# A change to a kernel

A Trainium2 kernel in raw Bass. Each change is traced through the code before it is run; then its result is given, and at the end why.

## The inputs

The reference program's inputs, by name, type and shape:

~~~text
x: float32 [64, 32, 256]
cond_2048: float32 [64, 256]
L0_cond_ada_w: float32 [256, 1536]
L0_cond_ada_b: float32 [1536]
L0_cond_qkv_w: float32 [256, 6144]
L0_cond_qkv_b: float32 [6144]
L0_cond_out_w: float32 [2048, 256]
L0_cond_out_b: float32 [256]
L0_cond_ffn_w1: float32 [256, 1024]
L0_cond_ffn_b1: float32 [1024]
L0_cond_ffn_w2: float32 [1024, 256]
L0_cond_ffn_b2: float32 [256]
L1_cond_W_ih: float32 [256, 768]
L1_cond_W_hh: float32 [256, 768]
L1_cond_b_ih: float32 [768]
L1_cond_b_hh: float32 [768]
L2_cond_rms_weight: float32 [256]
L2_cond_Wk: float32 [256, 256]
L2_cond_Wo: float32 [256, 256]
L2_cond_ln_gamma: float32 [256]
L2_cond_ln_beta: float32 [256]
L3_cond_coupling: float32 [256, 256]
L3_cond_bias: float32 [256]
~~~

## The kernel

This version passes the check below. Parts that the changes do not touch are left out, as marked.

~~~python
import numpy as np
import concourse.bass as bass
from concourse import mybir
F32 = mybir.dt.float32
F32R = mybir.dt.float32r
BF16 = mybir.dt.bfloat16
ACT = mybir.ActivationFunctionType
ALU = mybir.AluOpType
AX = mybir.AxisListType
P = 128
B, T, D = 64, 32, 256
KC = D // P
TOK = B * T
NG = 4
GT = TOK // NG
GB = B // NG
NT = GT // P
BT = P // T
HEADS, DH = 16, 128
NU = 4
HU = HEADS // NU
INNER = HEADS * DH
MLP = 4 * D
MC = MLP // P
# ... lines 25 to 43 left out
for _name, _n in (("ada_b", 12), ("qkv_b", 48), ("out_b", 2), ("ffn_b1", 8), ("ffn_b2", 2), ("b_ih", 6),
                  ("b_hh", 6), ("rms_w", 2), ("ln_gamma", 2), ("ln_beta", 2), ("l3_bias", 2)):
    VEC[_name] = _at
    _at += _n
# ... lines 48 to 59 stand in the diff
           "z_h1", "zc_n1", "h1")
GRU_ACT = ("r0", "z0", "zc0", "n0", "r1", "zc1", "z1", "n1")
GI_STEPS = (4, 9, 13, 18, 22, 27, 31, 36)
RK_ACT = ("V5", "th1a", "th1b", "sq1", "V4", "th2a", "th2b", "sq2", "th3a", "th3b", "sq3", "Da", "Db", "th4a", "th4b",
# ... lines 64 to 75 left out
LOG_EXP, EXP_TANH = "natural_log_exp_and_others", "exp_and_others"
# ... lines 77 to 83 left out
def build(nc, xT, cond, ada_w, qkv_w, out_w, ffn_w1, ffn_w2, w_ih, w_hh, wk, wo, coup, vecs, out):
    from contextlib import ExitStack
    ctx = ExitStack()
    base = (nc.sbuf_base + 127) // 128 * 128
    end = nc.sbuf_usable_end
    KB = 1024
# ... lines 90 to 99 left out
    with ctx:
        x_all, ada, vec, cnd, ones, eps_t, gb, idle, ones_r, perm = row(
            base, ("x_all", [P, KC, TOK], F32), ("ada", [P, 12, B], F32), ("vec", [P, NVEC], F32),
            ("cnd", [P, KC, B], F32), ("ones", [P, P], F32),
            ("eps_t", [P, 8], F32), ("gb", [P, 8], F32), ("idle", [P, P], BF16), ("ones_r", [P, P], F32R))
        W_hi, W_lo, a_w = row(perm, ("W_hi", [P, NU, KC, 3, HU * DH], F32R), ("W_lo", [P, NU, KC, 3, HU * DH], F32R))
        (wo_hi, wo_lo, stage, rs, x_hi0, x_lo0, x_hi1, x_lo1, qk, V, Pr, BD, o_hi, o_lo, mx, sm, a_end) = row(
            a_w, ("wo_hi", [P, HEADS, D], F32R), ("wo_lo", [P, HEADS, D], F32R), ("stage", [P, 3, HU * DH], F32),
            ("rs", [P, GT], F32),
            ("x_hi0", [P, KC, GT], F32R), ("x_lo0", [P, KC, GT], F32R),
            ("x_hi1", [P, KC, GT], F32R), ("x_lo1", [P, KC, GT], F32R),
            ("qk", [P, 2, 2, GT], F32), ("V", [P, NT, HU * DH], F32), ("Pr", [P, NT * HU, T], F32),
            ("BD", [P, NT * HU, P], F32), ("o_hi", [P, 2, GT], F32R), ("o_lo", [P, 2, GT], F32R),
            ("mx", [P, NT * HU], F32), ("sm", [P, NT * HU], F32))
# ... lines 114 to 116 left out
        x_hi, x_lo, xc, sq = (x_hi0, x_hi1), (x_lo0, x_lo1), (xc0, xc1), (sq0, sq1)
        q_off = perm + 2 * 48 * KB + 32 * KB + 6 * KB + 4 * KB * 2 + 2 * KB + 8 * KB
        early, early_end = place("early", [P, 3, HU * DH], F32, x_off + 8 * KB)
        assert early_end <= x_end
        ada_sb, _ = place("ada_sb", [P, KC, 6 * D], F32, q_off)
        (f1_raw, f2_raw, f1_hi, f1_lo, g_hi, f2_hi, f2_lo, m_hi0, m_lo0, g_lo, m_hi1, m_lo1, f_w) = row(
            perm, ("f1_raw", [P, KC, MLP], F32), ("f2_raw", [P, MC, D], F32),
            ("f1_hi", [P, KC, MLP], F32R), ("f1_lo", [P, KC, MLP], F32R), ("g_hi", [P, MC, GT], F32R),
            ("f2_hi", [P, MC, D], F32R), ("f2_lo", [P, MC, D], F32R),
# ... lines 126 to 130 left out
        (xorig, fc, fsq, frs, gel, ysc, ih_raw, hh, ih_hi, ih_lo, wk_sb, wo_sb, cp, blk, blk_part, f_end) = row(
            xtb_end, ("xorig", [P, KC, TOK], F32), ("fc", [P, KC, GT], F32),
            ("fsq", [P, KC, GT], F32), ("frs", [P, GT], F32), ("gel", [P, 2, GT], F32), ("ysc", [P, KC, GT], F32),
            ("ih_raw", [P, KC, 3 * D], F32), ("hh", [P, KC, 3 * D], F32),
            ("ih_hi", [P, KC, 3 * D], F32R), ("ih_lo", [P, KC, 3 * D], F32R),
            ("wk_sb", [P, KC, D], F32), ("wo_sb", [P, KC, D], F32), ("cp", [P, KC, D], F32),
# ... lines 137 to 148 left out
        (wqr, wo_c, wo_m, s_mx, s_rs, att, awo_sb, blk_old, s_end) = row(
            perm + 80 * KB, ("wqr", [P, KC, P], F32), ("wo_c", [P, KC, D], F32), ("wo_m", [P, KC], F32), ("s_mx", [P, 2, B], F32),
# ... lines 151 to 158 left out
        cpc, ident, db, off = row(off, ("cpc", [P, KC, D], F32), ("ident", [P, P], F32), ("db", [P, 8], F32))
        assert off <= xtb_end + 24 * KB
        ps = ctx.enter_context(nc.psum_tensor("ps", [P, 8, 512], F32))
        PJ = (0, 1)
        SB = 2
        OB = (3, 4)
        YB = (5, 6)
        TB = 7
        UP = (PJ[0], PJ[1], SB)
        ACC = (OB, YB, OB, PJ)
        def up_bank(k):
            return UP[k % 3] if k < MC * (NG - 1) else (*YB, SB)[k % 3]
        RK_PSUM = (("t3", 0, 0), ("U2", 0, 1), ("s1", 0, 2), ("s2", 0, 3),
                   ("s3", 0, 2), ("s4", 0, 3), ("qsq", 1, 0), ("V5", 6, 0))
        for n, bank, slot in RK_PSUM:
            rk[n] = ps[:, bank, KC * B * slot:KC * B * (slot + 1)].rearrange("p (c b) -> p c b", b=B)
        RK_BANK = ((SB, OB[0]), (OB[1], YB[0]))
        R_BANK, Z_BANK, N_BANK = (SB, OB[0]), (OB[1], YB[0]), (YB[1], TB)
# ... lines 177 to 183 stand in the diff
        ld_w = [sem(f"ld_w{i}") for i in range(2)]
        ld_ffn = [sem(f"ld_ffn{i}") for i in range(2)]
        ld_stage, ld_late, ld_early = sem("ld_stage"), sem("ld_late"), sem("ld_early")
        hi0, mod0, ld_ada2 = sem("hi0"), sem("mod0"), sem("ld_ada2")
        cen0, sqr0, x0_lo, w_lo0, w_lo1, w_v = (sem(n) for n in ("cen0", "sqr0", "x0_lo", "w_lo0", "w_lo1", "w_v"))
        consts, ada_mm, ada_dn, w_hi0, pool_w = (sem(n) for n in (
            "consts", "ada_mm", "ada_dn", "w_hi0", "pool_w"))
        ln_pe, ln_dve, ln_act, ln_pool, x1_hi, x1_lo = (sem(n) for n in (
# ... lines 192 to 199 stand in the diff
        l2_pe, l2_dve, l2_act, l2_pool, m_hi_s, m_lo_s, fw_1, fw_2 = (sem(n) for n in (
            "l2_pe", "l2_dve", "l2_act", "l2_pool", "m_hi_s", "m_lo_s", "fw_1", "fw_2"))
        l2_mod, acc_done, ld_xo, xo_done, new_rows, y_old_hi, y_old, gb_done = (sem(n) for n in (
            "l2_mod", "acc_done", "ld_xo", "xo_done", "new_rows", "y_old_hi", "y_old", "gb_done"))
        up_done, gel_done, glo_done, down_done, fgate, ffn_out = (sem(n) for n in (
            "up_done", "gel_done", "glo_done", "down_done", "fgate", "ffn_out"))
        iw_hi, iw_lo, y0_hi, y0_lo, y_part, y_split, gi_mm, gi_act = (sem(n) for n in (
            "iw_hi", "iw_lo", "y0_hi", "y0_lo", "y_part", "y_split", "gi_mm", "gi_act"))
        h0, gru_pe, gru_act, gru_dve, gru_out = (sem(n) for n in ("h0", "gru_pe", "gru_act", "gru_dve", "gru_out"))
        p_pe, p_dve, p_act, p_keys, p_mean, p_cen, p_y, p_sq, p_var, p_dev, p_norm, p_beta, p_fin, blk_done, blk7, p_y1, p_awo, p_late, p_mul1, p_pair = (
            sem(n) for n in ("p_pe", "p_dve", "p_act", "p_keys", "p_mean", "p_cen", "p_y", "p_sq", "p_var", "p_dev",
                             "p_norm", "p_beta", "p_fin", "blk_done", "blk7", "p_y1", "p_awo", "p_late", "p_mul1", "p_pair"))
        rk_pe, rk_act, rk_dve, rk_pool, rk0, db_done, id_ones, id_done, stored = (sem(n) for n in (
            "rk_pe", "rk_act", "rk_dve", "rk_pool", "rk0", "db_done", "id_ones", "id_done", "stored"))
        rk_th0, rk_first = sem("rk_th0"), sem("rk_first")
        last_row = sem("last_row")
        def col(name, i):
            return vec[:, VEC[name] + i:VEC[name] + i + 1]
        def ada_rows(which, g, c=None):
            lo = 2 * which
            bs = bass.ds(g * GB, GB) if not isinstance(g, int) else slice(g * GB, g * GB + GB)
            if c is not None:
                return ada[:, lo + c, bs].unsqueeze(2).to_broadcast([P, GB, T])
            return ada[:, lo:lo + 2, bs].unsqueeze(3).to_broadcast([P, KC, GB, T])
        def group(tile, g, c=None):
            ts = bass.ds(g * GT, GT) if not isinstance(g, int) else slice(g * GT, g * GT + GT)
# ... lines 226 to 232 left out
        def gate2(g, c, n):
            return ada[:, 2 * GATE2 + c, g * GB:g * GB + GB].unsqueeze(2).to_broadcast([P, GB, n])
        def batch_part(tile, c, lo, hi):
            return tile[:, c, 0:GT].rearrange("p (t b) -> p t b", b=B)[:, :, lo:hi]
        def quarter(tile, j, c=None):
            rows = tile[:, :, 8 * j:8 * j + 8, :]
            return rows.rearrange("p c t b -> p c (t b)") if c is None else rows[:, c].rearrange("p t b -> p (t b)")
        def by_row(tile, j):
            return tile[:, 8 * j:8 * j + 8, :].rearrange("p t b -> p (t b)").unsqueeze(1).to_broadcast([P, KC, GT])
# ... lines 242 to 248 left out
        def _(sp):
            def flat(tile):
                return tile[:, :, :].rearrange("p a b -> p (a b)")
            first = ADA_FIRST * P
            sp.dma_start(x_all[:, :, 0:GT], xT[:, :, 0:GT]).then_inc(ld_x0, 16)
            sp.dma_start(cnd[:, :, :], cond).then_inc(ld_v, 16)
# ... lines 255 to 262 stand in the diff
            for u in range(1, NU + 1):
                for kc in range(u == 1, KC if u < NU else 0):
                    if n == 1:
                        sp.wait_ge(w_lo1, 1)
                        sp.wait_ge(w_v, 2)
                    else:
                        sp.wait_ge(pool_w, 2 * n)
                    sp.dma_start(flat(stage), qkv_w[u, :, kc, :]).then_inc(ld_stage, 16)
                    n += 1
                sp.wait_ge(pool_w, 2 * n)
                sp.dma_start(stage[:, 0:2, :].rearrange("p a b -> p (a b)"),
                             out_w[:, HU * (u - 1) * D:HU * u * D]).then_inc(ld_stage, 16)
                n += 1
            n = NU * (NG - 1) + 1
            sp.wait_ge(proj_done, 12 * n)
            sp.dma_start(f1_raw[:, :, :], ffn_w1).then_inc(ld_ffn[0], 16)
            sp.wait_ge(proj_done, 12 * (n + 1))
            sp.dma_start(f2_raw[:, :, :], ffn_w2).then_inc(ld_ffn[1], 16)
            sp.wait_ge(out_done, 1 + HEADS * NG)
            sp.dma_start(xorig[:, :, :], xT).then_inc(ld_xo, 16)
            sp.wait_ge(gate_done, 1 + len(GATE) * NG)
            sp.dma_start(ih_raw[:, :, :], w_ih).then_inc(ld_late, 16)
            sp.dma_start(hh[:, :, :], w_hh).then_inc(ld_late, 16)
            sp.dma_start(wk_sb[:, :, :], wk).then_inc(ld_late, 16)
            sp.dma_start(wo_sb[:, :, :], wo).then_inc(ld_late, 16)
            sp.dma_start(cp[:, :, :], coup).then_inc(ld_late, 16)
            for i, (lo, hi) in enumerate(((0, 8), (8, 16), (16, 24), (24, T - 1))):
                sp.wait_ge(rk_pool, rk_pool_count(hi, "store"))
                sp.dma_start(out[:, :, lo:hi, :], xtb[:, :, lo:hi, :]).then_inc(stored, 16)
            sp.wait_ge(last_row, 1)
            sp.dma_start(out[:, :, T - 1:T, :], xtb[:, :, T - 1:T, :]).then_inc(stored, 16)
            sp.wait_ge(stored, 80)
        @block.tensor
        def _(pe):
            start_counts(pe, "pe")
            def three(out_, pairs, first=True, last=True):
                n = 3 * len(pairs)
                i = 0
                for lh, ll, rh, rl in pairs:
                    for lhsT, rhs in ((lh, rh), (ll, rh), (lh, rl)):
                        r = pe.matmul(out_, lhsT, rhs, start=first and i == 0, stop=last and i == n - 1)
                        i += 1
                return r
            def stat(src, s):
                for c in range(KC):
                    r = pe.matmul(ps[:, TB, :], ones[:, :], src[c], start=c == 0, stop=c == KC - 1)
                r.then_inc(s, 1)
            def stat_of_sum(src, s):
                pe.wait_ge(ones_done, 1)
# ... lines 312 to 346 stand in the diff
                if p == 0:
                    if u == 0:
                        pe.wait_ge(*((x1_lo, ng + 1) if n else (x0_lo, 1)))
                        pe.wait_ge(w_lo0, 1)
# ... lines 351 to 357 left out
                xh, xl = x_hi[ng % 2], x_lo[ng % 2]
                if kind == "v":
                    ts = slice(i * P, i * P + P)
                    r = three(o, [(xh[:, c, ts], xl[:, c, ts], W_hi[:, u, c, 2, :], W_lo[:, u, c, 2, :])
                                  for c in range(KC)])
                else:
                    t, hs = "qk".index(kind), slice(i * DH, i * DH + DH)
                    tiles = [(W_hi[:, u, c, t, hs], W_lo[:, u, c, t, hs], xh[:, c, :], xl[:, c, :]) for c in range(KC)]
                    if n == 0 and p == 0:
                        for j in range(2):
                            three(ps[:, PJ[j], :], [(W_hi[:, u, 0, j, hs], W_lo[:, u, 0, j, hs], xh[:, 0, :], xl[:, 0, :])], last=False)
                        pe.wait_ge(x1_lo, 1)
                        pe.wait_ge(w_lo1, 1)
                        r = three(o, tiles[1:], first=False)
                    elif n == 0 and p == 1:
                        r = three(o, tiles[1:], first=False)
# ... lines 374 to 376 left out
            def scores(n, h):
# ... lines 378 to 381 left out
                for i in range(NT):
                    for j in range(BT):
                        t = slice(i * P + j * T, i * P + j * T + T)
                        r = pe.matmul(ps[j * T:j * T + T, SB, (i * HU + h) * T:(i * HU + h) * T + T],
                                      qk[:, 0, h % 2, t], qk[:, 1, h % 2, t], start=True, stop=True)
                r.then_inc(scores_done, 1)
            def pv(U, h):
# ... lines 389 to 393 left out
                for i in range(NT):
                    r = pe.matmul(ps[:, OB[h % 2], i * P:i * P + P], V[:, i, h * DH:h * DH + DH],
                                  BD[:, i * HU + h, :], start=True, stop=True)
                r.then_inc(pv_done, 1)
            def head_sum(U, u, h, g):
# ... lines 399 to 403 left out
                k = HU * u + h
                for c in range(KC):
                    cs = slice(c * P, c * P + P)
                    r = three(ps[:, YB[c], :], [(wo_hi[:, k, cs], wo_lo[:, k, cs], o_hi[:, h % 2, :], o_lo[:, h % 2, :])],
                              first=k == 0, last=k == HEADS - 1)
# ... lines 409 to 419 left out
            def idle_matmuls(n):
                for _ in range(n):
                    pe.matmul(ps[:, PJ[0], 0:P], idle[:, :], idle[:, :], start=True, stop=True)
            pe.wait_ge(idle_done, 1)
# ... lines 424 to 430 left out
            pe.wait_ge(ld_ada2, 16)
# ... lines 432 to 461 left out
            def l2_mean(g):
                pe.wait_ge(x_sum, SUMS1 + g + 1)
                pe.wait_ge(*((l2_act, 2 * g) if g else (ln_act, 2 * NG)))
                stat_of_sum(fsq_r if g else x_hi[0], l2_pe)
            def l2_var(g):
                pe.wait_ge(sq_sum, SUMS1 + g + 1)
                stat_of_sum(fsq_r if g else x_hi[0], l2_pe)
            def up(k):
# ... lines 470 to 472 left out
                if k == 0:
                    pe.wait_ge(fw_1, 2)
                    pe.wait_ge(act_evac, 6 * NU * NG)
                    pe.wait_ge(dve_evac, 6 * NU * NG)
# ... lines 477 to 483 left out
            def down(k):
# ... lines 485 to 495 left out
                for c in range(KC):
                    cs = slice(c * P, c * P + P)
                    r = three(ps[:, ACC[g][c], :], [(f2_hi[:, m, cs], f2_lo[:, m, cs], g_hi[:, m, :], g_lo[:, m, :])],
                              first=m == 0, last=m == MC - 1)
# ... lines 500 to 654 left out
            def variance(j):
                rows = yt2[:, :, 8 * j:8 * j + 8, :]
# ... lines 657 to 730 left out
                chunks_in_turn(t, 4)
        @block.scalar
        def _(act):
            def ln_square(g):
# ... lines 735 to 744 stand in the diff
                if g > 1:
                    act.wait_ge(ln_pool, 3 * (g - 1))
                act.activation(rs[:, :], ps[:, TB, :], ACT.Sqrt, bias=eps_t[:, 0:1]).then_inc(ln_act, 1)
            def high(g):
                act.wait_ge(ln_pool, 3 * g)
                act.activation(x_hi[g % 2][:, :, :], xc[g % 2][:, :, :], ACT.Copy).then_inc(x1_hi, 1)
            def query(n, u, h):
# ... lines 752 to 756 left out
                act.activation(qk[:, 0, h % 2, :], ps[:, PJ[0], :], ACT.Identity,
                               bias=col("qkv_b", HU * u + h)).then_inc(act_evac, 1)
            def value(n, i):
# ... lines 760 to 762 left out
                act.activation(V[:, i, :], ps[:, PJ[0], :], ACT.Copy).then_inc(act_evac, 1)
            def exp(U):
                act.wait_ge(soft, len(SOFT) * U + 2)
                act.activation(Pr[:, :, :], Pr[:, :, :], ACT.Exp, scale=DH ** -0.5).then_inc(exp_done, 1)
            def out_high(U, u, h):
                act.wait_ge(pv_done, 1 + 4 * U + h + 1)
                act.wait_ge(out_done, 1 + 4 * U + max(h - 1, 0))
                act.activation(o_hi[:, h % 2, :], ps[:, OB[h % 2], :], ACT.Identity,
                               bias=col("qkv_b", 2 * HEADS + HU * u + h)).then_inc(ohi_done, 1)
# ... lines 772 to 789 stand in the diff
            exp(0)
            value(0, 2)
            def l2_square(g):
                act.wait_ge(l2_dve, 2 * g + 1)
                act.activation((fsq if g else sq[0])[:, :, :], (fc if g else xc[0])[:, :, :], ACT.Square).then_inc(l2_act, 1)
            def l2_sqrt(g):
# ... lines 796 to 798 left out
                act.activation((frs if g else rs)[:, :], ps[:, TB, :], ACT.Sqrt, bias=eps_t[:, 0:1]).then_inc(l2_act, 1)
            def m_high(g):
                if g == 0:
                    act.wait_ge(proj_done, 12 * (NU * (NG - 1) + 2))
                if g == 1:
                    act.wait_ge(proj_done, 12 * NU * NG)
                if g > 1:
                    act.wait_ge(up_done, MC * (g - 1))
                for c in range(KC):
                    act.wait_ge(*((l2_mod, at(g - 1, LN2_MOD, f"shift{c}")) if g else (l2_pool, 3)))
                    act.activation(m_hi[g % 2][:, c, :], (fc if g else xc[0])[:, c, :], ACT.Copy).then_inc(m_hi_s, 1)
            def hidden(k):
# ... lines 811 to 814 left out
                act.activation(gel[:, k % 2, :], ps[:, up_bank(k), :], ACT.Gelu, bias=col("ffn_b1", m)).then_inc(gel_done, 1)
                if g:
                    act.wait_ge(*((down_done, (MC - 1) * (g - 1) + m + 1) if m < MC - 1 else (acc_done, KC * g)))
                act.activation(g_hi[:, m, :], ps[:, up_bank(k), :], ACT.Gelu, bias=col("ffn_b1", m)).then_inc(gel_done, 1)
            def attention(g, last):
                for u in range(NU):
                    U = NU * g + u
                    n, un = U + 1, (u + 1) % NU
                    project = not (last and u == NU - 1)
# ... lines 824 to 834 left out
                    if u == 1 and not last:
                        ln_sqrt(g + 1)
# ... lines 837 to 882 left out
            def gates_out(j, n):
                m = n if j else FIRST_GATES[n]
                act.wait_ge(gi_mm, 6 * j + n + 1)
                act.activation(gi[:, m, 8 * j:8 * j + 8, :].rearrange("p t b -> p (t b)"), ps[:, PJ[n % 2], :],
                               ACT.Identity, bias=gb[:, m:m + 1]).then_inc(gi_act, 1)
            def recur(t):
# ... lines 889 to 895 left out
                def keep_out(c):
                    act.activation(zcg[:, c, :], az[:, c, :], ACT.Sigmoid, scale=-1.0).then_inc(gru_act, 1)
# ... lines 898 to 900 left out
                def first(*numbers):
# ... lines 902 to 932 left out
            def first_scaled():
                for name, factor in (("V3", K3), ("V4", K4)):
                    act.activation(rk[name][:, :, :], rk["P"][:, :, :], ACT.Copy, scale=factor).then_inc(rk_first, 1)
                act.activation(rk["w4"][:, :, :], rk["qraw"][:, :, :], ACT.Square, scale=(C_ / 3) ** 0.5).then_inc(rk_first, 1)
# ... lines 937 to 945 left out
            def inverse_rms(cols, bank, matmul, ln):
                act.wait_ge(p_pe, at(0, POOL_PE, matmul))
                act.activation(s_rs[:, cols], ps[:, bank, 0:cols.stop - cols.start], ACT.Ln, bias=eps_t[:, 0:1]).then_inc(p_act, 1)
                act.wait_ge(p_act, act_event(ln))
                act.activation(s_rs[:, cols], s_rs[:, cols], ACT.Exp, scale=-0.5).then_inc(p_act, 1)
# ... lines 951 to 958 left out
            act.activation(s_at[:, :, :], s_at[:, :, :], ACT.Exp).then_inc(p_act, 1)
            act.wait_ge(p_pe, at(0, POOL_PE, "blocks1"))
            act.activation(s_out1[:, :, :].rearrange("p n b -> p (n b)"), ps[:, BLK_OUT[1], :], ACT.Copy).then_inc(p_act, 1)
            act.activation(rk["V5"][:, :, :], rk["P"][:, :, :], ACT.Copy, scale=K5).then_inc(rk_first, 1)
# ... lines 963 to 965 left out
            def log_var(j):
                act.wait_ge(p_var, j + 1)
                act.activation(frs4[:, 8 * j:8 * j + 8, :].rearrange("p t b -> p (t b)"), ps[:, VAR_BANK[j], :], ACT.Ln,
                               bias=eps_t[:, 0:1]).then_inc(p_dev, 1)
            def inverse_dev(j):
                f4 = frs4[:, 8 * j:8 * j + 8, :].rearrange("p t b -> p (t b)")
                act.wait_ge(p_dev, (1, 3, 4, 5)[j])
                act.activation(f4 if j else ps[:, VAR_BANK[j], :], f4, ACT.Exp, scale=-0.5).then_inc(p_dev, 1)
            def drive(t):
                if t in (8, 16, 24):
                    act.wait_ge(p_fin, t // 8)
                for c in range(KC):
                    act.activation(rk[f"D{t % 3}"][:, c, :], xtb[:, c, min(t, T), :], ACT.Identity, scale=C_,
                                   bias=db[:, c:c + 1]).then_inc(rk_first if t == 1 else rk_act, 1)
            def scaled(name, factor):
                act.activation(rk[name][:, :, :], rk["P"][:, :, :], ACT.Copy, scale=factor).then_inc(rk_act, 1)
# ... lines 982 to 994 left out
            for t in range(T):
# ... lines 996 to 1002 left out
                def square(src, factor):
                    act.activation(rk["qsq"][:, :, :], rk[src][:, :, :], ACT.Square, scale=factor ** 0.5).then_inc(rk_act, 1)
# ... lines 1005 to 1026 left out
        def _(dve):
            dve.memset(idle[:, :], 0.0).then_inc(idle_done, 1)
            start_counts(dve, "dve")
            dve.memset(ones[:, :], 1.0 / D)
            dve.memset(eps_t[:, :], LN_EPS).then_inc(consts, 1)
            dve.wait_ge(consts, 1)
            dve.tensor_copy(ones_r[:, :], ones[:, :]).then_inc(ones_done, 1)
            def ln_center(g):
                dve.wait_ge(ln_pe, 2 * g + 1)
# ... lines 1036 to 1039 left out
                dve.tensor_tensor(xc[g % 2][:, :, :], group(x_all, g),
                                  ps[:, TB, :].unsqueeze(1).to_broadcast([P, KC, GT]), ALU.subtract).then_inc(ln_dve, 1)
            def ln_recip(g):
                dve.wait_ge(ln_act, 2 * g + 2)
                dve.reciprocal(rs[:, :], rs[:, :]).then_inc(ln_dve, 1)
            def low(g):
                dve.wait_ge(x1_hi, g)
                dve.tensor_tensor(x_lo[g % 2][:, :, :], xc[g % 2][:, :, :], x_hi[g % 2][:, :, :].bitcast(F32), ALU.subtract).then_inc(x1_lo, 1)
# ... lines 1048 to 1053 left out
            def value(n, i):
# ... lines 1055 to 1057 left out
                dve.tensor_copy(V[:, i, :], ps[:, PJ[1], :]).then_inc(dve_evac, 1)
# ... lines 1059 to 1066 left out
            def soft_a(U):
                dve.wait_ge(scores_done, 4 * U + 4)
                dve.reduce_max(mx[:, :], S, axis=AX.X).then_inc(soft, 1)
                soft_wait(U, "max")
                if U % NU == 1 and U > NU:
                    dve.wait_ge(gate_done, 1 + len(GATE) * (U // NU))
                dve.tensor_tensor(Pr[:, :, :], S, mx[:, :].unsqueeze(2).to_broadcast(whole), ALU.subtract).then_inc(soft, 1)
            def soft_b(U):
                dve.wait_ge(exp_done, U + 1)
                dve.reduce_sum(sm[:, :], Pr[:, :, :], axis=AX.X).then_inc(soft, 1)
                soft_wait(U, "sum")
                dve.reciprocal(sm[:, :], sm[:, :]).then_inc(soft, 1)
                soft_wait(U, "recip")
                dve.tensor_tensor(Pr[:, :, :], Pr[:, :, :], sm[:, :].unsqueeze(2).to_broadcast(whole), ALU.mult).then_inc(soft, 1)
# ... lines 1081 to 1086 left out
            def l2_center(g):
                dve.wait_ge(l2_pe, 2 * g + 1)
                if g == 0:
                    dve.wait_ge(proj_done, 12 * NU * (NG - 1))
                if g > 1:
                    dve.wait_ge(m_lo_s, KC * g)
                dve.tensor_tensor((fc if g else xc[0])[:, :, :], group(x_all, g),
                                  ps[:, TB, :].unsqueeze(1).to_broadcast([P, KC, GT]), ALU.subtract).then_inc(l2_dve, 1)
            def l2_recip(g):
                dve.wait_ge(l2_act, 2 * g + 2)
                f = frs if g else rs
                dve.reciprocal(f[:, :], f[:, :]).then_inc(l2_dve, 1)
            def l2_norm(g):
                dve.wait_ge(l2_dve, 2 * g + 2)
                dve.tensor_tensor(fc[:, :, :], fc[:, :, :], frs[:, :].unsqueeze(1).to_broadcast([P, KC, GT]),
                                  ALU.mult).then_inc(l2_mod, 1)
            def l2_modulate(g, which, op, needs):
                for c in range(KC):
                    dve.wait_ge(l2_mod, at(g - 1, LN2_MOD, needs[c]))
                    rows = by_batch(fc[:, c, :])
                    dve.tensor_tensor(rows, rows, ada_rows(which, g, c), op).then_inc(l2_mod, 1)
            def l2_scale(g):
                l2_modulate(g, SCALE2, ALU.mult, ("norm", "norm"))
            def l2_shift(g):
                l2_modulate(g, SHIFT2, ALU.add, ("scale0", "scale1"))
            def m_low(g):
                for c in range(KC):
                    dve.wait_ge(m_hi_s, KC * g + c + 1)
                    dve.tensor_tensor(m_lo[g % 2][:, c, :], (fc if g else xc[0])[:, c, :], m_hi[g % 2][:, c, :].bitcast(F32),
# ... lines 1116 to 1120 left out
            def gate(g):
                scratch = Pr[:, :, :].rearrange("p a s -> p (a s)")
                dve.wait_ge(out_done, 1 + 16 * g + 16)
                dve.wait_ge(soft, len(SOFT) * min(NU * g + NU + 1, NU * NG))
                for c in range(KC):
                    if c:
                        dve.wait_ge(gate_done, 1 + at(g, GATE, "add0"))
                    dve.scalar_tensor_tensor(by_batch(scratch), by_batch(ps[:, YB[c], :]), col("out_b", c),
                                             ada_rows(GATE1, g, c), ALU.add, ALU.mult).then_inc(gate_done, 1)
                    dve.wait_ge(gate_done, 1 + at(g, GATE, f"gate{c}"))
                    dve.tensor_tensor(group(x_all, g, c), group(x_all, g, c), scratch, ALU.add).then_inc(gate_done, 1)
            def ada_add(lo, hi, home, done=ada_dn):
                for j in range(lo, hi):
                    one = 1.0 if j // 2 in (SCALE1, SCALE2) else 0.0
                    r = dve.tensor_scalar(ada[:, j, :], home(j), col("ada_b", j), one, ALU.add, ALU.add)
                r.then_inc(done, 1)
            dve.wait_ge(ln_pe, 1)
            for c in range(KC):
                dve.tensor_tensor(xc[0][:, c, :], group(x_all, 0, c), ps[:, TB, :], ALU.subtract).then_inc(ln_dve if c else cen0, 1)
            dve.wait_ge(ld_v, 32)
            dve.wait_ge(ada_mm, 1)
            first_home = lambda j: ps[:, OB[0], j * B:j * B + B]
            ada_add(2 * SCALE1, 2 * SCALE1 + 2, first_home, scale_dn)
            dve.wait_ge(scale_dn, 1)
# ... lines 1145 to 1167 stand in the diff
                dve.tensor_tensor(rows, rows, ada_rows(SHIFT1, 0, c), ALU.add).then_inc(mod0, 1)
            def first_x_low(c, done):
# ... lines 1170 to 1176 stand in the diff
            first_norm(1)
            first_x_low(0, x0_lo)
            first_shift(1)
            first_low(1, w_lo1)
# ... lines 1181 to 1183 left out
            for h in range(HU):
# ... lines 1185 to 1195 left out
            def attention(g, last):
                for u in range(NU):
                    U = NU * g + u
                    n, un = U + 1, (u + 1) % NU
                    project = not (last and u == NU - 1)
# ... lines 1201 to 1232 left out
            def last_unit():
                U, u = NU * NG - 1, NU - 1
# ... lines 1235 to 1249 left out
            def ffn_gate(g):
                for c in range(KC):
# ... lines 1252 to 1254 left out
                    dve.scalar_tensor_tensor(by_batch(ysc[:, c, :]), by_batch(ps[:, ACC[g][c], :]), col("ffn_b2", c),
                                             gate2(g, c, T), ALU.add, ALU.mult).then_inc(fgate, 1)
# ... lines 1257 to 1284 left out
            def tail_gate(c, rows, n):
                dve.scalar_tensor_tensor(rows(ysc[:, c, :]), rows(ps[:, ACC[NG - 1][c], :]), col("ffn_b2", c),
                                         gate2(NG - 1, c, n), ALU.add, ALU.mult).then_inc(fgate, 1)
# ... lines 1288 to 1316 left out
            def prepare_rk(t):
# ... lines 1318 to 1325 left out
                if t == 4:
                    dve.tensor_scalar(rk["P"][:, :, :], cnd[:, :, :], C_, -C_ * SHIFT, ALU.mult, ALU.add).then_inc(rk_dve, 1)
# ... lines 1328 to 1331 left out
            def recur(t):
# ... lines 1333 to 1347 left out
                def r_hn(c):
                    pe_(f"hn{c}")
                    act_(f"r{c}")
                    dve.scalar_tensor_tensor(rn[:, c, :], ps[:, N_BANK[c], 0:B], col("b_hh", 4 + c), rg[:, c, :],
                                             ALU.add, ALU.mult).then_inc(gru_dve, 1)
# ... lines 1353 to 1355 left out
                def z_h(c):
                    act_(f"z{c}")
                    dve.tensor_tensor(zh[:, c, :], zg[:, c, :], old[:, c, :], ALU.mult).then_inc(gru_dve, 1)
                def zc_n(c):
                    act_(f"n{c}")
                    dve.tensor_tensor(zn[:, c, :], ng[:, c, :], zcg[:, c, :], ALU.mult).then_inc(gru_dve, 1)
# ... lines 1362 to 1366 left out
                def inputs(first, later):
                    if t % 8 == 0:
                        dve.wait_ge(gi_act, 6 * (t // 8) + (later if t else first))
# ... lines 1370 to 1433 left out
            awo = ps[:, SB, 0:KC * B].rearrange("p (c b) -> p c b", b=B)
            sum_inverse = s_mx[:, 0, :].unsqueeze(1).to_broadcast([P, KC, B])
            step("awo", dve.tensor_tensor(awo, att[:, :, :], sum_inverse, ALU.mult))
            dve.tensor_tensor(awo_sb[:, :, :], att[:, :, :], sum_inverse, ALU.mult).then_inc(p_awo, 1)
            done("awo")
            def add_att(j):
                dve.wait_ge(p_cen, 2 * j + 2)
                for c in range(KC):
                    rows = yt[:, c, 8 * j:8 * j + 8, :]
                    r = dve.tensor_tensor(rows, rows, awo[:, c, :].unsqueeze(1).to_broadcast([P, 8, B]), ALU.add)
# ... lines 1444 to 1452 left out
            for c in range(KC):
                r = dve.scalar_tensor_tensor(quarter(yt, 0, c), quarter(yt, 0, c), col("ln_gamma", c), ps[:, VAR_BANK[0], :],
                                             ALU.mult, ALU.mult)
# ... lines 1456 to 1461 left out
            M, Ad, Su = ALU.mult, ALU.add, ALU.subtract
# ... lines 1463 to 1465 left out
            for t in range(T):
# ... lines 1467 to 1472 left out
                def coupling(k, c):
                    dve.wait_ge(rk_pe, 8 * t + 2 * (k - 1) + c + 1)
                    return ps[:, RK_BANK[k % 2][c], 0:B]
# ... lines 1476 to 1486 left out
                inc(STT(r_["U2"], r_["P"], -K2, r_[f"D{t % 3}"], M, Ad))
                mine("U2")
                inc(STT(r_["Z2"], r_["q"], 1 - A_ * C_, r_["U2"], M, Ad))
                if t:
                    act_done("sq1")
# ... lines 1492 to 1499 stand in the diff
                inc(STT(r_["t3"], r_["q"], 0.5, r_["U3"], M, Ad))
                if t == 0:
                    dve.wait_ge(rk_first, 1 + RK_FIRST.index("V5"))
                inc(STT(r_["s1"], r_["q"], W1, r_["V5"], M, Ad))
                mine("t3")
# ... lines 1505 to 1512 stand in the diff
                inc(STT(r_["s2"], r_["q2"], W2, r_["s1"], M, Ad))
                mine("q3b")
                inc(STT(r_["Z4"], r_["q3"], 2 * (1 - A_ * C_), r_["b4"], M, Ad))
                mine("s2")
# ... lines 1517 to 1524 stand in the diff
                if t < T - 1:
                    inc(STT(r_["s4"], r_["q4"], W4, r_["s3"], M, Ad))
                    mine("s4")
                    inc(dve.tensor_scalar(r_["P"], r_["s4"], C_ * (CLAMP - SHIFT), C_ * (-CLAMP - SHIFT), ALU.min, ALU.max))
                act_done("sq4")
                inc(STT(r_["w4"], r_["qsq"], -(C_ + 1) / 3, r_["q4"], Ad, M))
                if t == T - 1:
# ... lines 1532 to 1539 stand in the diff
            dve.wait_ge(p_fin, 3)
            for c in range(KC):
                dve.wait_ge(rk_pe, 8 * T - KC + c + 1)
                dve.wait_ge(rk_dve, ended + 1)
# ... lines 1544 to 1552 left out
        def _(pool):
            TT, TS = pool.tensor_tensor, pool.tensor_scalar
            def modulate(buf, factors, which_scale, which_shift, g, s_dve, s_pool, before=0):
                pool.wait_ge(s_dve, 2 * (g + before) + 2)
                TT(buf[:, :, :], buf[:, :, :], factors[:, :].unsqueeze(1).to_broadcast([P, KC, GT]), ALU.mult).then_inc(s_pool, 1)
                pool.wait_ge(s_pool, 3 * g + 1)
                b4 = buf[:, :, :].rearrange("p c (b t) -> p c b t", t=T)
                for i, (which, op) in enumerate(((which_scale, ALU.mult), (which_shift, ALU.add))):
                    for c in range(KC):
                        r = TT(b4[:, c], b4[:, c], ada_rows(which, g + before, c), op)
# ... lines 1563 to 1571 stand in the diff
            for kc in range(KC):
                TT(W_lo[:, 0, kc, 2, :], first_raw[kc][:, 2 * HU * DH:], W_hi[:, 0, kc, 2, :].bitcast(F32), ALU.subtract).then_inc(w_v, 1)
            n = 0
            def split(hi, lo, src):
                nonlocal n
                pool.wait_ge(*((ld_stage, 16 * n) if n else (ld_early, 16)))
                TS(hi, src, 1.0, 0.0, ALU.mult, ALU.add).then_inc(pool_w, 1)
# ... lines 1579 to 1592 stand in the diff
                TT(to[:, 0, :], a, b, ALU.add).then_inc(sum_part, 1)
                pool.wait_ge(sum_part, 2 * parts + 1)
                TS(to_r[:, 1, :], to[:, 0, :], 1.0, 0.0, ALU.mult, ALU.add).then_inc(sum_part, 1)
                pool.wait_ge(sum_part, 2 * parts + 2)
                TT(to_r[:, 0, :], to[:, 0, :], to_r[:, 1, :].bitcast(F32), ALU.subtract).then_inc(done, 1)
                parts += 1
            def sum_inputs(g, to, to_r):
                split_sum(group(x_all, g, 0), group(x_all, g, 1), to, to_r, x_sum)
# ... lines 1601 to 1608 stand in the diff
                sum_squares(sq[g % 2], x_hi[g % 2], ln_act, 2 * g + 1)
                modulate(xc[g % 2], rs, SCALE1, SHIFT1, g - 1, ln_dve, ln_pool, 1)
            def l2_sum(g):
                pool.wait_ge(gate_done, 1 + len(GATE) * (g + 1))
                if g:
                    pool.wait_ge(l2_pe, 2 * g)
                else:
                    pool.wait_ge(proj_done, 12 * NU * (NG - 1))
                sum_inputs(g, *((fsq, fsq_r) if g else (sq[0], x_hi[0])))
            def l2_sum_squares(g):
                sum_squares(*((fsq, fsq_r) if g else (sq[0], x_hi[0])), l2_act, 2 * g + 1)
            def ffn_high(hi, src, ld, unit, s_w):
                pool.wait_ge(ld, 16)
                pool.wait_ge(proj_done, 12 * (NU * (NG - 1) + unit))
                TS(hi[:, :, :], src[:, :, :], 1.0, 0.0, ALU.mult, ALU.add).then_inc(s_w, 1)
            def ffn_low(lo, hi, src, unit, s_w):
                pool.wait_ge(proj_done, 12 * (NU * (NG - 1) + unit))
# ... lines 1626 to 1632 left out
            def finish(g, t0=0):
                rows = by_batch if t0 == 0 else other_rows
                for c in range(KC):
                    pool.wait_ge(fgate, KC * g + c + 1 + (KC if t0 else 0))
                    pool.wait_ge(xo_done, g + 1)
                    TT(xtb[:, c, t0:T, g * GB:g * GB + GB].rearrange("p t b -> p b t"), rows(ysc[:, c, :]),
                       rows(group(xorig, g, c)), ALU.add).then_inc(ffn_out, 1)
# ... lines 1640 to 1655 left out
            modulate(xc[0], rs, SCALE2, SHIFT2, 0, l2_dve, l2_pool)
# ... lines 1657 to 1714 left out
            pool.affine_select(ident[:, :], rk["m"][:, :, :].rearrange("p c b -> p (c b)"), [[-1, P]], ALU.is_equal, 0.0, base=0,
                               channel_multiplier=1).then_inc(id_done, 1)
# ... lines 1717 to 1723 left out
            TT(s_wb1[:, :, :], s_out1[:, :, :], s_at[:, :, :], ALU.mult).then_inc(p_mul1, 1)
            pool.wait_ge(p_awo, 1)
            for c in range(KC):
                rows = yt[:, c, 8:16, :]
# ... lines 1728 to 1732 left out
            def late_rows(n):
                j, i = 1 + n // 6, n % 6
                c, y, x = i % KC, quarter(yt, j, i % KC), quarter(xtb, j, i % KC)
                if i < 2:
                    pool.wait_ge(p_dev, 5 + j)
                    TT(y, y, frs4[:, 8 * j:8 * j + 8, :].rearrange("p t b -> p (t b)"), ALU.mult).then_inc(p_late, 1)
                    return
                pool.wait_ge(p_late, n - 1)
                if i < 4:
                    TS(y, y, col("ln_gamma", c), col("ln_beta", c), ALU.mult, ALU.add).then_inc(p_late, 1)
# ... lines 1743 to 1812 left out
~~~

## The check

Each version is built for the chip and then run in the instruction-level simulator with its race detector on. The run must end, and the outputs must be finite and agree with the reference within bounds. A version can fail by a data race, a semaphore race, a deadlock, NaN or inf, wrong values, a read of memory that it has not written, or a refusal by the build. The simulator fills memory that was never written with NaN and refuses most reads of bytes that still belong to an earlier tile.

## Change 1, to the kernel above

~~~diff
--- before.py
+++ after.py
@@ -48,12 +48,12 @@
 NVEC = _at
 SHIFT1, SCALE1, GATE1, SHIFT2, SCALE2, GATE2 = range(6)
 ADA_FIRST = 4
-IDLE_LOAD, IDLE_SPREAD, IDLE_FIRST = 44, 26, 16
+IDLE_LOAD, IDLE_ADA, IDLE_FIRST = 44, 14, 16
 SOFT = ("max", "sub", "sum", "recip", "norm", "tr0", "tr1", "tr2", "tr3")
 GATE = ("gate0", "add0", "gate1", "add1")
 FIRST_GATES = (0, 1, 2, 4, 3, 5)
 LN2_MOD = ("norm", "scale0", "scale1", "shift0", "shift1")
-SUMS1 = NG - 2
+SUMS1 = NG - 1
 LAG = 2
 GRU_PE = ("r0", "r1", "z0", "hn0", "z1", "hn1")
 GRU_DVE = ("pre_r0", "pre_r1", "pre_z0", "r_hn0", "pre_n0", "z_h0", "pre_z1", "zc_n0", "r_hn1", "h0", "pre_n1",
@@ -177,7 +177,6 @@
         BLK_OUT = (TB, SB)
         MEAN_BANK, VAR_BANK = (*PJ, *PJ), (OB[0], TB, *PJ)
         first_raw = (BD[:, 0:12, :].rearrange("p a b -> p (a b)"), stage[:, :, :].rearrange("p a b -> p (a b)"))
-        row_inv, row_diag, row_ident = gb[:, 0:NT], V[:, NT - 2, :], V[:, NT - 1, 0:P]
         def sem(name):
             return ctx.enter_context(nc.semaphore(name))
         ld_x, ld_x0, ld_v, ld_ada = sem("ld_x"), sem("ld_x0"), sem("ld_v"), sem("ld_ada")
@@ -192,8 +191,8 @@
             "ln_pe", "ln_dve", "ln_act", "ln_pool", "x1_hi", "x1_lo"))
         proj_done, act_evac, dve_evac, scores_done, soft, exp_done = (sem(n) for n in (
             "proj_done", "act_evac", "dve_evac", "scores_done", "soft", "exp_done"))
-        row_sum, row_one, row_done, row_inverse, row_spread, idle_done, scale_dn, scaled0, normed0 = (sem(n) for n in (
-            "row_sum", "row_one", "row_done", "row_inverse", "row_spread", "idle_done", "scale_dn", "scaled0", "normed0"))
+        log_dn, idle_done, scale_dn, scaled0, normed0 = (sem(n) for n in (
+            "log_dn", "idle_done", "scale_dn", "scaled0", "normed0"))
         x_sum, sq_sum, sum_part, ones_done = (sem(n) for n in ("x_sum", "sq_sum", "sum_part", "ones_done"))
         pv_done, ohi_done, olo_done, out_done, gate_done = (sem(n) for n in (
             "pv_done", "ohi_done", "olo_done", "out_done", "gate_done"))
@@ -255,8 +254,8 @@
             sp.dma_start(ada_sb[:, :, 0:first], ada_w[:, :, 0:first]).then_inc(ld_ada, 16)
             sp.dma_start(vec[:, :], vecs).then_inc(ld_v, 16)
             sp.dma_start(BD[:, 0:12, :].rearrange("p a b -> p (a b)"), qkv_w[0, :, 0, :]).then_inc(ld_w[0], 16)
+            sp.dma_start(ada_sb[:, :, first:], ada_w[:, :, first:]).then_inc(ld_ada2, 16)
             sp.dma_start(flat(stage), qkv_w[0, :, 1, :]).then_inc(ld_w[1], 16)
-            sp.dma_start(ada_sb[:, :, first:], ada_w[:, :, first:]).then_inc(ld_ada2, 16)
             sp.dma_start(flat(early), qkv_w[1, :, 0, :]).then_inc(ld_early, 16)
             sp.dma_start(x_all[:, :, GT:TOK], xT[:, :, GT:TOK]).then_inc(ld_x, 16)
             n = 1
@@ -312,35 +311,23 @@
                 pe.matmul(ps[:, TB, :], ones_r[:, :], src[:, 1, :], start=True, stop=False)
                 pe.matmul(ps[:, TB, :], ones_r[:, :], src[:, 0, :], start=False, stop=True).then_inc(s, 1)
             def ln_mean(g):
-                if g > 1:
-                    pe.wait_ge(x_sum, g - 1)
+                if g:
+                    pe.wait_ge(x_sum, g)
                     pe.wait_ge(ln_act, 2 * g)
                     stat_of_sum(x_hi[g % 2], ln_pe)
                     return
-                if g:
-                    pe.wait_ge(ln_act, 2 * g)
-                    pe.wait_ge(ld_x, 16)
-                else:
-                    pe.wait_ge(ld_x0, 16)
+                pe.wait_ge(ld_x0, 16)
                 stat([group(x_all, g, c) for c in range(KC)], ln_pe)
             def ln_var(g):
                 if g == 0:
                     for c in range(KC):
                         pe.wait_ge(*((ln_act, 1) if c else (sqr0, 1)))
-                        for j in range(NT):
-                            r = pe.matmul(ps[:, OB[1], c * NT + j:c * NT + j + 1], sq[0][:, c, j * P:j * P + P], ones[:, 0:1],
-                                          start=True, stop=True)
+                        r = pe.matmul(ps[:, OB[1], :], ones[:, :], sq[0][:, c, :], start=c == 0, stop=c == KC - 1)
                     r.then_inc(ln_pe, 1)
-                    idle_matmuls(IDLE_SPREAD)
-                    pe.wait_ge(ln_dve, 2)
-                    pe.matmul(ps[:, SB, :], ones[:, :], row_diag, start=True, stop=True).then_inc(row_spread, 1)
+                    idle_matmuls(IDLE_ADA)
                     return
-                if g > 1:
-                    pe.wait_ge(sq_sum, g - 1)
-                    stat_of_sum(x_hi[g % 2], ln_pe)
-                    return
-                pe.wait_ge(ln_act, 2 * g + 1)
-                stat([sq[g % 2][:, c, :] for c in range(KC)], ln_pe)
+                pe.wait_ge(sq_sum, g)
+                stat_of_sum(x_hi[g % 2], ln_pe)
             def proj(n, ng, u, piece):
                 kind, i = piece
                 p = {"q": 2 * i, "k": 2 * i + 1, "v": 8 + i}[kind]
@@ -735,10 +722,6 @@
                 act.wait_ge(ln_dve, 2 * g + 1)
                 act.activation(sq[g % 2][:, :, :], xc[g % 2][:, :, :], ACT.Square).then_inc(ln_act, 1)
             def ln_sqrt(g):
-                if g == 0:
-                    act.wait_ge(row_sum, 1)
-                    act.activation(row_inv, row_inv, ACT.Sqrt, bias=eps_t[:, 0:1]).then_inc(ln_act, 1)
-                    return
                 act.wait_ge(ln_pe, 2 * g + 2)
                 if g == 1:
                     act.wait_ge(x1_lo, 1)
@@ -772,18 +755,21 @@
             def first_high(kc):
                 act.wait_ge(ld_w[kc], 16)
                 act.activation(W_hi[:, 0, kc, :, :].rearrange("p a b -> p (a b)"), first_raw[kc], ACT.Copy).then_inc(w_hi0, 1)
-            act.preload_act_table(ACT.Sqrt)
+            act.preload_act_table_set(LOG_EXP)
             act.wait_ge(consts, 1)
             for c in range(KC):
                 act.wait_ge(*((ln_dve, 1) if c else (cen0, 1)))
                 act.activation(sq[0][:, c, :], xc[0][:, c, :], ACT.Square).then_inc(ln_act if c else sqr0, 1)
             first_high(0)
-            ln_sqrt(0)
-            first_high(1)
+            act.wait_ge(ln_pe, 2)
+            act.activation(rs[:, :], ps[:, OB[1], :], ACT.Ln, bias=eps_t[:, 0:1]).then_inc(log_dn, 1)
+            act.wait_ge(log_dn, 1)
+            act.activation(rs[:, :], rs[:, :], ACT.Exp, scale=-0.5).then_inc(ln_act, 1)
             for c in range(KC):
                 act.wait_ge(mod0, c + 1)
                 act.activation(x_hi[0][:, c, :], xc[0][:, c, :], ACT.Copy).then_inc(hi0, 1)
-            act.preload_act_table(ACT.Exp)
+                if c == 0:
+                    first_high(1)
             for h in range(HU):
                 query(0, 0, h)
             value(0, 0)
@@ -1145,23 +1131,15 @@
             for c in range(KC):
                 dve.wait_ge(*((ln_act, 1) if c else (sqr0, 1)))
                 rows = by_batch(xc[0][:, c, :])
-                dve.tensor_tensor(rows, rows, ada_rows(SCALE1, 0, c), ALU.mult).then_inc(scaled0, 1)
-            dve.wait_ge(ln_pe, 2)
-            dve.reduce_sum(row_inv, ps[:, OB[1], 0:KC * NT].rearrange("p (c j) -> p j c", j=NT), axis=AX.X).then_inc(row_sum, 1)
+                dve.tensor_tensor(rows, rows, ada_rows(SCALE1, 0, c), ALU.mult).then_inc(ln_dve if c else scaled0, 1)
             ada_add(2 * SHIFT1, 2 * SHIFT1 + 2, first_home)
-            dve.wait_ge(ln_act, 2)
-            dve.reciprocal(row_inv, row_inv).then_inc(row_inverse, 1)
-            dve.wait_ge(row_inverse, 1)
-            dve.wait_ge(row_done, 1)
-            dve.tensor_tensor(row_diag.rearrange("p (j i) -> p j i", i=P), row_ident.unsqueeze(1).to_broadcast([P, NT, P]),
-                              row_inv.unsqueeze(2).to_broadcast([P, NT, P]), ALU.mult).then_inc(ln_dve, 1)
             def first_low(kc, done):
                 dve.wait_ge(w_hi0, kc + 1)
                 dve.tensor_tensor(W_lo[:, 0, kc, 0:2, :].rearrange("p a b -> p (a b)"), first_raw[kc][:, 0:2 * HU * DH],
                                   W_hi[:, 0, kc, 0:2, :].rearrange("p a b -> p (a b)").bitcast(F32), ALU.subtract).then_inc(done, 1)
             def first_norm(c):
-                dve.wait_ge(scaled0, c + 1)
-                dve.tensor_tensor(xc[0][:, c, :], xc[0][:, c, :], ps[:, SB, :], ALU.mult).then_inc(normed0, 1)
+                dve.wait_ge(*((ln_dve, 2) if c else (scaled0, 1)))
+                dve.tensor_tensor(xc[0][:, c, :], xc[0][:, c, :], rs[:, :], ALU.mult).then_inc(normed0, 1)
             def first_shift(c):
                 dve.wait_ge(normed0, c + 1)
                 rows = by_batch(xc[0][:, c, :])
@@ -1170,7 +1148,7 @@
                 dve.wait_ge(hi0, c + 1)
                 dve.tensor_tensor(x_lo[0][:, c, :], xc[0][:, c, :], x_hi[0][:, c, :].bitcast(F32), ALU.subtract).then_inc(done, 1)
             first_low(0, w_lo0)
-            dve.wait_ge(row_spread, 1)
+            dve.wait_ge(ln_act, 2)
             dve.wait_ge(ada_dn, 1)
             first_norm(0)
             first_shift(0)
@@ -1492,8 +1470,8 @@
                 else:
                     dve.wait_ge(rk_first, 1 + RK_FIRST.index("sq1"))
                 inc(STT(r_["w"], r_["qsq" if t else "w4"], -(C_ + 1), r_["q"], Ad, M))
+                a1 = coupling(1, 0)
                 mine("w1")
-                a1 = coupling(1, 0)
                 inc(dve.tensor_tensor(half("q2", 0), a1, half("w", 0), Su))
                 inc(dve.tensor_tensor(half("q2", 1), coupling(1, 1), half("w", 1), Su))
                 pool("U3", t - 1)
@@ -1505,8 +1483,8 @@
                 inc(STT(r_["Z3"], r_["q2"], -A_ * C_, r_["t3"], M, Ad))
                 act_done("sq2")
                 inc(STT(r_["w"], r_["qsq"], -C_, r_["q2"], Ad, M))
+                a2 = coupling(2, 0)
                 mine("w2")
-                a2 = coupling(2, 0)
                 inc(dve.tensor_tensor(half("q3", 0), a2, half("w", 0), Su))
                 inc(dve.tensor_tensor(half("q3", 1), coupling(2, 1), half("w", 1), Su))
                 pool("b4")
@@ -1517,8 +1495,8 @@
                 inc(STT(r_["s3"], r_["q3"], W3, r_["s2"], M, Ad))
                 act_done("sq3")
                 inc(STT(r_["w"], r_["qsq"], -2 * C_, r_["q3"], Ad, M))
+                a3 = coupling(3, 0)
                 mine("w3")
-                a3 = coupling(3, 0)
                 inc(STT(half("q4", 0), a3, 2.0, half("w", 0), M, Su))
                 inc(STT(half("q4", 1), coupling(3, 1), 2.0, half("w", 1), M, Su))
                 mine("q4b")
@@ -1532,8 +1510,8 @@
                     break
                 mine("P")
                 inc(dve.tensor_tensor(r_["E1"], r_[f"D{(t + 1) % 3}"], r_["P"], Su))
+                a4 = coupling(4, 0)
                 mine("w4")
-                a4 = coupling(4, 0)
                 inc(STT(half("qraw", 0), a4, 1 / 3, half("w4", 0), M, Su))
                 inc(STT(half("qraw", 1), coupling(4, 1), 1 / 3, half("w4", 1), M, Su))
             ended = RK_START + at(T - 1, RK_DVE, "q4b")
@@ -1563,9 +1541,6 @@
                     r.then_inc(s_pool, 1)
                     if i == 0:
                         pool.wait_ge(s_pool, 3 * g + 2)
-            pool.memset(row_ident, float(D)).then_inc(row_one, 1)
-            pool.wait_ge(row_one, 1)
-            pool.affine_select(row_ident, row_ident, [[-1, P]], ALU.is_equal, 0.0, base=0, channel_multiplier=1).then_inc(row_done, 1)
             pool.wait_ge(ada_dn, 1)
             pool.wait_ge(x1_lo, 1)
             pool.wait_ge(w_hi0, 2)
@@ -1579,14 +1554,6 @@
                 pool.wait_ge(pool_w, 2 * n + 1)
                 TT(lo, src, hi.bitcast(F32), ALU.subtract).then_inc(pool_w, 1)
                 n += 1
-            flat = stage[:, :, :].rearrange("p a b -> p (a b)")
-            for u in range(1, NU + 1):
-                for kc in range(KC if u < NU else 0):
-                    split(W_hi[:, u, kc, :, :].rearrange("p a b -> p (a b)"),
-                          W_lo[:, u, kc, :, :].rearrange("p a b -> p (a b)"), flat if n else early[:, :, :].rearrange("p a b -> p (a b)"))
-                hs = slice(HU * (u - 1), HU * u)
-                split(wo_hi[:, hs, :].rearrange("p a b -> p (a b)"), wo_lo[:, hs, :].rearrange("p a b -> p (a b)"),
-                      flat[:, 0:HU * D])
             parts = 0
             def split_sum(a, b, to, to_r, done):
                 nonlocal parts
@@ -1601,8 +1568,20 @@
             def sum_squares(of, of_r, squares, count):
                 pool.wait_ge(squares, count)
                 split_sum(of[:, 0, :], of[:, 1, :], of, of_r, sq_sum)
+            flat = stage[:, :, :].rearrange("p a b -> p (a b)")
+            for u in range(1, NU + 1):
+                for kc in range(KC if u < NU else 0):
+                    split(W_hi[:, u, kc, :, :].rearrange("p a b -> p (a b)"),
+                          W_lo[:, u, kc, :, :].rearrange("p a b -> p (a b)"), flat if n else early[:, :, :].rearrange("p a b -> p (a b)"))
+                if u == 1:
+                    pool.wait_ge(ld_x, 16)
+                    sum_inputs(1, sq[1], x_hi[1])
+                if u == 2:
+                    sum_squares(sq[1], x_hi[1], ln_act, 3)
+                hs = slice(HU * (u - 1), HU * u)
+                split(wo_hi[:, hs, :].rearrange("p a b -> p (a b)"), wo_lo[:, hs, :].rearrange("p a b -> p (a b)"),
+                      flat[:, 0:HU * D])
             modulate(xc[1], rs, SCALE1, SHIFT1, 0, ln_dve, ln_pool, 1)
-            pool.wait_ge(ld_x, 16)
             for g in range(2, NG):
                 pool.wait_ge(proj_done, 48 * (g - 1))
                 sum_inputs(g, sq[g % 2], x_hi[g % 2])
~~~

### Trace

1. The hunks in order.
   - Constants: IDLE_ADA 14 replaces IDLE_SPREAD 26; SUMS1 goes from NG-2 = 2 to NG-1 = 3.
   - `row_inv`, `row_diag`, `row_ident` (in gb and V) and the `row_*` semaphores go; `log_dn` comes.
   - SP: the `ld_ada2` load moves ahead of `ld_w[1]`.
   - PE: `ln_mean(1)` and `ln_var(1)` use pool sums in x_hi[1]; `ln_var(0)` fills all of bank OB[1] = 4 and no longer writes SB.
   - ACT: the set LOG_EXP is preloaded; Ln and Exp write rs; `first_high(1)` moves between the two x_hi[0] copies.
   - DVE: the second scaling increments ln_dve; `first_norm` multiplies by rs.
   - DVE, Runge-Kutta part: four pairs of waits swap.
   - Pool: the identity goes; the sums of group 1 enter the split loop, and the `ld_x` wait moves up.

2. Semaphore counts for group 0. ln_dve gets 1 from the center of c=1 and 2 from the scaling of c=1; `ln_center(1)` gives 3 and `ln_recip(1)` 4. Pool's modulate of xc[1] waits for 2*(0+1)+2 = 4, as required. ln_act gets 1 from the square of c=1, 2 from Exp and 3 from `ln_square(1)`. `first_norm(0)` waits scaled0 at 1 and `first_norm(1)` waits ln_dve at 2, so each covers its own scaling. Nothing printed needs scaled0 at 2 any more. The counts agree.

3. The new statistic. PE writes `ps[:, OB[1], :]`, 512 fp32 = 2 KiB, one bank, start at c=0 and stop at c=1. It waits sqr0 then ln_act 1, so both squares are complete. `ones` holds 1/D, giving the mean square over 256 rows on all partitions. ACT waits `ln_pe, 2`, writes Ln into rs, waits log_dn, then computes Exp with scale -0.5: 1/sqrt(var+eps). rs is [P, GT], matching xc[0][:, c, :]. The Trainium skill says `natural_log_exp_and_others` has both functions and that copies and similar cheap ones are in every set. DVE waits `ln_act, 2` before reading rs. The next writer of rs, `ln_sqrt(1)`, waits `x1_lo, 1`, which follows both norms through mod0 and hi0. No gap appears here.

4. Does anything overwrite bank OB[1] while ACT reads it? PE formerly waited `ln_dve, 2` after the row sum and now runs idle matmuls into PJ[0]. Then comes `pe.wait_ge(ld_ada2, 16)` and eight remaining ada chunks, 8*64 = 512 columns, a full bank. Their home is in left-out lines. The first four chunks are in OB[0], read by `first_home`; a full bank would not fit beside them. The first later projection waits x0_lo, hence ln_act 2, so attention's use of OB[1] is ordered. Only the unseen ada home stays open, and no printed line puts it in OB[0] or OB[1].

5. Is there a cycle through the moved `first_high(1)`? ACT needs mod0 1. DVE reaches it after `first_low(0)` (w_hi0 1, already given by `first_high(0)`), ln_act 2 (Exp, earlier on ACT), ada_dn 1, norm and shift of c=0. ACT then copies c=0, runs `first_high(1)` (ld_w[1] has no gate on SP) and waits mod0 2. DVE meanwhile does `first_norm(1)`, `first_x_low(0)` with hi0 1, and `first_shift(1)` giving mod0 2, before `first_low(1)` needs w_hi0 2. Every wait is met by an earlier instruction, so the cycle does not exist.

6. Pool sums for group 1, first trips. u=1: split n=0 reads `early`, split n=1 reads stage, then `ld_x`, then sum into sq[1] and x_hi[1]. In KiB from perm, W takes 96, wo 32, stage 6, rs 2, then x_hi0 136–140, x_lo0 to 144, x_hi1 144–148, x_lo1 to 152; ada_sb starts at 152. So x_hi1 is not under ada_sb. `early` sits at x_off + 8 KiB, in the xc/sq area, possibly under sq[1]. Split n=1 waits pool_w 3, and unit increments make 3 require both n=0 instructions, so `early` is fully read before sq[1] is written. That overlap is closed.

7. The chain for group 1: x_sum 1 lets PE run `stat_of_sum(x_hi[1])`, ln_pe 3, `ln_center(1)` ln_dve 3, `ln_square(1)` writes sq[1], ln_act 3. Pool at u=2 waits ln_act 3 and rewrites sq[1] and x_hi[1]; PE's first read of x_hi[1] is behind that by ln_pe. sq_sum 1 lets PE do the variance, ln_pe 4, then `ln_sqrt(1)`. `high(1)` writes x_hi[1] only after ln_pool 3, downstream of that read. The center's read of x_all group 1 inherits `ld_x` through pool, x_sum and PE.

8. Can pool stop PE by waiting on ln_act 3 before later splits? At that point W of u=1 and u=2 and wo of the first unit are complete (n = 0, 1, 2, 3, 4). SP's stage loads wait pool_w, w_lo1 and w_v only. The remaining splits are wo of the second unit and the later weights. ACT's `if u == 1 and not last: ln_sqrt(g + 1)` shows the square comes no later than unit 1; its exact place is left out. Nothing printed puts a head sum of unit 1 before it. Stage counts are unchanged, since the sums add no pool_w.

9. Later counts. x_sum and sq_sum now get one each for g = 1, 2, 3, so 3, and l2 waits SUMS1+g+1 = 4 for g=0 and 7 for g=3, matching. sum_part waits use `parts`, started at 0 before the first call; part 0 ends at 2 and part 1 waits 3. `sum_squares` for g=2 waits ln_act 5, consistent with two per group. The functions are defined before the loop uses them.

10. Runge-Kutta swaps: `coupling(k, 0)` waits rk_pe and returns a slice; `mine` still stands before the instruction using both. For t=0, k=1 the wait is 1, for t=16 it is 129; neither changes, and both remain ahead of the read. Removing row_inv, row_diag and row_ident releases gb and V before their ordinary writers.

11. Weighing: no printed line yields a certain fault. The riskiest new access is ACT's Ln from OB[1] now that PE does not wait for ln_dve 2; `act.wait_ge(ln_pe, 2)` orders its data, and x0_lo orders attention's later writes. The unseen ada bank and the place of `ln_square(1)` leave some doubt. The forecast is a pass.

Verdict before the run: it passes the check (chance of passing: 80 in 100).

### Result

The version passed the check. It also gave the right result on a Trainium2 chip.

## Why change 1 passed

A near version deadlocked:

~~~text
DeadlockException: Deadlock detected!
simulate(): machine quiescent with 57 timeline(s) still parked — deadlock:
  core 0 I-12031: parked on SemWait { wait: SyncWait { sync_type: semaphore, id: 127, ant_name: Some("ln_act"), wait_mode: sem_ge_imm, wait_value: Some(3), wait_reg: None }, receive_overhead_ns: 35 }
  core 0 I-194: parked on SemWait { wait: SyncWait { sync_type: semaphore, id: 124, ant_name: Some("pool_w"), wait_mode: sem_ge_imm, wait_value: Some(12), wait_reg: None }, receive_overhead_ns: 0 }
[cut]
~~~

From that version to this one:

~~~diff
--- before.py
+++ after.py
@@ -1132,5 +1132,5 @@
                 dve.wait_ge(*((ln_act, 1) if c else (sqr0, 1)))
                 rows = by_batch(xc[0][:, c, :])
-                dve.tensor_tensor(rows, rows, ada_rows(SCALE1, 0, c), ALU.mult).then_inc(scaled0, 1)
+                dve.tensor_tensor(rows, rows, ada_rows(SCALE1, 0, c), ALU.mult).then_inc(ln_dve if c else scaled0, 1)
             ada_add(2 * SHIFT1, 2 * SHIFT1 + 2, first_home)
             def first_low(kc, done):
@@ -1139,5 +1139,5 @@
                                   W_hi[:, 0, kc, 0:2, :].rearrange("p a b -> p (a b)").bitcast(F32), ALU.subtract).then_inc(done, 1)
             def first_norm(c):
-                dve.wait_ge(scaled0, c + 1)
+                dve.wait_ge(*((ln_dve, 2) if c else (scaled0, 1)))
                 dve.tensor_tensor(xc[0][:, c, :], xc[0][:, c, :], rs[:, :], ALU.mult).then_inc(normed0, 1)
             def first_shift(c):
~~~

The count of `ln_dve` is the weakest place. The old kernel's second `ln_dve` increment came from the DVE instruction writing `row_diag`, which this change removes. Group 1 still counts from two: `ln_square` waits `ln_dve, 2 * g + 1`, which is 3.

The passing version replaces the lost increment with `.then_inc(ln_dve if c else scaled0, 1)`. The center of c=1 makes 1, its scaling 2, `ln_center(1)` 3.

In the near version both scalings increment `scaled0`, so `ln_center(1)` brings `ln_dve` only to 2. ACT's `ln_square(1)` never starts and `ln_act` stays at 2. The message shows this: I-12031 is parked on `ln_act` at 3, the value of Pool's `sum_squares(sq[1], x_hi[1], ln_act, 3)`. Pool has by then finished five splits, so `pool_w` is 10, and I-194, parked on `pool_w` at 12, fits SP's load at n = 6. The ACT wait is not among the printed message lines, so that link is likely, read from the code.

The rule comes from the code: where later waits use absolute counts, a removed increment must be replaced or those waits changed to match. A hang on the chip for the near version is not run; the passing version was right on the chip.

The trace in hindsight. Step 2 decided it: it counted `ln_dve` as 1, 2, 3 and 4, and step 7 carried the 3 through `ln_square(1)` to `ln_act` 3, the wait on which the near version parks. 

Step 4 rested on the left-out home of the eight later ada chunks, and step 8 on the left-out place of `ln_square(1)`. The pass settles in the simulator that neither hangs or races there; the right result on the chip agrees.

To carry over. When a change deletes an instruction that increments a semaphore whose later waits use absolute counts, recount every later wait and check which new instruction supplies the missing increment.
